# A change to a kernel

A Trainium2 kernel in Tile for eight cores. Each change is traced through the code before it is run; then its result is given, and at the end why.

## The inputs

From the reference program:

~~~python
kernel_name = 'mk_seq_postln_d1_jaxref_r8_d3b959'
~~~

The reference program's inputs, by name, type and shape, before any split over the cores:

~~~text
L0_attn_x: bfloat16 [16, 512, 128]
L0_attn_wq: bfloat16 [128, 1024]
L0_attn_wk_down: bfloat16 [128, 64]
L0_attn_wv_down: bfloat16 [128, 64]
L0_attn_wk_up: bfloat16 [32, 128]
L0_attn_wv_up: bfloat16 [32, 128]
L0_attn_wo: bfloat16 [1024, 128]
L0_ffn_w1_w: bfloat16 [512, 128]
L0_ffn_w1_s: bfloat16 [512]
L0_ffn_w2_w: bfloat16 [512, 128]
L0_ffn_w2_s: bfloat16 [512]
L0_ffn_h1_w: bfloat16 [512, 512]
L0_ffn_h1_s: bfloat16 [512]
L0_ffn_h2_w: bfloat16 [512, 512]
L0_ffn_h2_s: bfloat16 [512]
L0_ffn_w3_w: bfloat16 [128, 512]
L0_ffn_w3_s: bfloat16 [128]
~~~

## The kernel

This version passes the check below.

~~~python
import concourse.bass as bass
import concourse.tile as tile
from concourse import mybir
from concourse.libnrt import (
    PhysicalAddress,
    get_dma_mask_from_physical,
    logical_to_physical_core_id,
)
from concourse.masks import make_identity
BF = mybir.dt.bfloat16
F32 = mybir.dt.float32
ACT = mybir.ActivationFunctionType
ALU = mybir.AluOpType
ET = mybir.EngineType
X = mybir.AxisListType.X
def input_shard_spec():
    return {"L0_attn_x": (("core_a", "core_b", "hbm"), None, None)}
def kernel(tc, ins, outs):
    nc = tc.nc
    out = outs[0]
    x = ins["L0_attn_x"]
    B, T, D, H, G, L = 2, 512, 128, 8, 2, 32
    SC = 128 ** -0.5
    from contextlib import ExitStack
    with ExitStack() as es:
        cp = es.enter_context(tc.tile_pool(name="const", bufs=1))
        wk = es.enter_context(tc.tile_pool(name="work", bufs=2))
        big = es.enter_context(tc.tile_pool(name="big", bufs=2, space=bass.MemoryType.PSUM))
        sm = es.enter_context(tc.tile_pool(name="sm", bufs=4, space=bass.MemoryType.PSUM))
        def ct(shape, dt, name):
            return cp.tile(shape, dt, name=name)
        x_nat = [ct([128, 4, 128], BF, f"xn{b}") for b in range(B)]
        wq_all = ct([128, 1024], BF, "wq")
        wq = [wq_all[:, 0:512], wq_all[:, 512:1024]]
        wku = ct([32, 128], BF, "wku")
        wvu = ct([32, 128], BF, "wvu")
        wkd = ct([128, 64], BF, "wkd")
        wvd = ct([128, 64], BF, "wvd")
        wo = ct([128, 8, 128], BF, "wo")
        w1 = ct([128, 4, 128], BF, "w1")
        w2 = ct([128, 4, 128], BF, "w2")
        h1 = ct([128, 4, 512], BF, "h1")
        h2 = ct([128, 4, 512], BF, "h2")
        w3 = ct([128, 512], BF, "w3")
        sc_bf = ct([128, 17], BF, "scbf")
        sy, sa = nc.sync, nc.scalar
        sy.dma_start(out=x_nat[0][:], in_=x[0].rearrange("(p t) d -> p t d", t=4))
        sa.dma_start(out=wkd[:], in_=ins["L0_attn_wk_down"][:, :])
        sy.dma_start(out=wq[0], in_=ins["L0_attn_wq"][:, 0:512])
        sa.dma_start(out=wku[:], in_=ins["L0_attn_wk_up"][:, :])
        sy.dma_start(out=wvd[:], in_=ins["L0_attn_wv_down"][:, :])
        sy.dma_start(out=wq[1], in_=ins["L0_attn_wq"][:, 512:1024])
        sy.dma_start(out=x_nat[1][:], in_=x[1].rearrange("(p t) d -> p t d", t=4))
        sy.dma_start(out=wvu[:], in_=ins["L0_attn_wv_up"][:, :])
        sy.dma_start(out=w1[:], in_=ins["L0_ffn_w1_w"].rearrange("(p t) i -> p t i", t=4))
        sy.dma_start(out=w2[:], in_=ins["L0_ffn_w2_w"].rearrange("(p t) i -> p t i", t=4))
        sy.dma_start(out=h1[:], in_=ins["L0_ffn_h1_w"].rearrange("(p t) i -> p t i", t=4))
        for k, nm in enumerate(["w1_s", "w2_s", "h1_s", "h2_s"]):
            sy.dma_start(out=sc_bf[:, 4 * k:4 * k + 4], in_=ins["L0_ffn_" + nm].rearrange("(p t) -> p t", t=4))
        sy.dma_start(out=sc_bf[:, 16:17], in_=ins["L0_ffn_w3_s"].rearrange("(p t) -> p t", t=1))
        sy.dma_start(out=wo[:], in_=ins["L0_attn_wo"].rearrange("(h e) m -> e h m", h=8))
        sy.dma_start(out=h2[:], in_=ins["L0_ffn_h2_w"].rearrange("(p t) i -> p t i", t=4))
        sy.dma_start(out=w3[:], in_=ins["L0_ffn_w3_w"][:, :])
        warm = ct([128, 512], BF, "warm")
        nc.vector.memset(warm[:], 0.0)
        ident = ct([128, 128], BF, "ident")
        make_identity(nc, ident[:])
        wps = sm.tile([128, 512], F32, name="wps", tag="sm")
        def keep_warm(n, w=128):
            for _ in range(n):
                nc.tensor.matmul(wps[:, 0:w], lhsT=warm[:, 0:128], rhs=warm[:, 0:w], start=True, stop=True)
        V = ct([128, B, 4, G, 33], BF, "V")
        nc.gpsimd.memset(V[:, :, :, :, 32:33], 1.0)
        nhalf = ct([128, 4], F32, "nhalf")
        nc.gpsimd.memset(nhalf[:], -0.5)
        s_f = ct([128, 17], F32, "sf")
        def evac(eng, dst, src):
            if eng == "a":
                nc.scalar.copy(dst, src)
            else:
                nc.vector.tensor_copy(dst, src)
        def transpose4(dst, srcs, np_=128, eng="v"):
            ps = sm.tile([128, 4, 128], BF, name="tp", tag="sm")
            for k, s in enumerate(srcs):
                nc.tensor.transpose(ps[:, k, 0:np_], s, ident[0:np_, 0:np_])
            evac(eng, dst, ps[:, 0:len(srcs), 0:np_])
        xT_all = ct([128, B, 512], BF, "xT")
        xT = [xT_all[:, b, :] for b in range(B)]
        def do_xT(b, engs="vv"):
            xv = xT[b].rearrange("d (p t) -> d t p", t=4)
            pss = [sm.tile([128, 2, 128], BF, name="tpx", tag="sm") for _ in range(2)]
            for t in range(4):
                nc.tensor.transpose(pss[t // 2][:, t % 2, :], x_nat[b][:, t, :], ident[:])
            for hf in range(2):
                evac(engs[hf], xv[:, 2 * hf:2 * hf + 2, :], pss[hf][:])
        wkdT = ct([32, G, 128], BF, "wkdT")
        Wk = ct([128, G, 128], BF, "Wk")
        def do_wkdT():
            ps = sm.tile([32, G, 128], BF, name="pswk", tag="sm")
            for g in range(G):
                nc.tensor.transpose(ps[:, g, :], wkd[:, 32 * g:32 * g + 32], ident[:])
            nc.vector.tensor_copy(wkdT[:], ps[:])
        def do_Wk(eng="v"):
            ps = sm.tile([128, G, 128], F32, name="psW", tag="sm")
            for g in range(G):
                nc.tensor.matmul(ps[:, g, :], lhsT=wkdT[:, g, :], rhs=wku[:], start=True, stop=True)
            evac(eng, Wk[:], ps[:])
        qT = [[ct([128, 4, 512], BF, "qT00")]]
        kT = [[ct([128, 512], BF, "kT00")]]
        def do_k(b, g, eng="v"):
            ps = sm.tile([128, 512], F32, name="psk", tag="sm")
            nc.tensor.matmul(ps[:], lhsT=Wk[:, g, :], rhs=xT[b], start=True, stop=True)
            evac(eng, kT[b][g][:], ps[:])
        def do_q(b, g, h, eng="v"):
            ps = sm.tile([128, 512], F32, name="psq", tag="sm")
            nc.tensor.matmul(ps[:], lhsT=wq[g][:, 128 * h:128 * h + 128], rhs=xT[b], start=True, stop=True)
            evac(eng, qT[b][g][:, h, :], ps[:])
        wqT = ct([128, 8, 128], BF, "wqT")
        wkuT = ct([128, 1, 32], BF, "wkuT")
        A = [ct([128, 128], BF, f"A{g}") for g in range(G)]
        wkr = ct([128, G, 4, 32], BF, "wkr")
        qa = {(b, g): ct([128, 512], BF, f"qa{b}{g}") for b, g in [(0, 1), (1, 0), (1, 1)]}
        kr = {k: ct([128, 512], BF, f"kr{k[0]}{k[1]}") for k in qa}
        def do_wqT(g, eng="v"):
            transpose4(wqT[:, 4 * g:4 * g + 4, :], [wq[g][:, 128 * k:128 * k + 128] for k in range(4)], eng=eng)
        def do_A(g, eng="v"):
            ps = sm.tile([128, 128], F32, name="psA", tag="sm")
            for h in range(4):
                nc.tensor.matmul(ps[:, 32 * h:32 * h + 32], lhsT=wqT[:, 4 * g + h, :], rhs=wkuT[:, 0, :], start=True, stop=True)
            evac(eng, A[g][:], ps[:])
        def do_kr(b, g, eng="v"):
            ps = sm.tile([128, 512], F32, name="psk", tag="sm")
            nc.tensor.matmul(ps[:], lhsT=wkr[:, g, :, :].rearrange("d c l -> d (c l)"), rhs=xT[b], start=True, stop=True)
            evac(eng, kr[b, g][:], ps[:])
        def do_qa(b, g, eng="v"):
            ps = sm.tile([128, 512], F32, name="psq", tag="sm")
            nc.tensor.matmul(ps[:], lhsT=A[g][:], rhs=xT[b], start=True, stop=True)
            evac(eng, qa[b, g][:], ps[:])
        def do_v(b):
            ps = sm.tile([128, 4, G, 32], F32, name="psv", tag="sm")
            for j in range(4):
                nc.tensor.matmul(ps[:, j, :, :].rearrange("p g l -> p (g l)"), lhsT=xT[b][:, 128 * j:128 * j + 128], rhs=wvd[:], start=True, stop=True)
            nc.vector.tensor_copy(V[:, b, :, :, 0:32], ps[:])
        ynT = [[ct([128, 512], BF, f"ynT{b}{g}") for g in range(G)] for b in range(B)]
        halves = [(b, g, hp) for b in range(B) for g in range(G) for hp in range(2)]
        WID = [512, 384, 384]
        P = {}
        def score(k, jj):
            b, g, hp = halves[k]
            if hp == 0:
                P[b, g, jj] = wk.tile([128, 4, WID[jj]], BF, name=f"P{jj}")
            pt = P[b, g, jj]
            ps = big.tile([128, 2, 512], F32, name="ps", tag="big")
            for j, o in ([(jj, 0)] if jj < 2 else [(2, 0), (3, 256)]):
                for c in range(2):
                    h = 2 * hp + c
                    if (b, g) == (0, 0):
                        lhsT, rhs = kT[b][g][:, 128 * j:128 * j + 128], qT[b][g][:, h, 128 * j:512]
                    else:
                        rows = slice(32 * h, 32 * h + 32)
                        lhsT, rhs = kr[b, g][rows, 128 * j:128 * j + 128], qa[b, g][rows, 128 * j:512]
                    nc.tensor.matmul(ps[:, c, o:o + 512 - 128 * j], lhsT=lhsT, rhs=rhs, start=True, stop=True)
            nc.scalar.activation(pt[:, 2 * hp:2 * hp + 2, :], ps[:, :, 0:WID[jj]], ACT.Exp, scale=SC)
            if jj < 2:
                v = pt[:, 2 * hp:2 * hp + 2, 0:128]
                pat = [[0, 2], [1, 128]]
                nc.gpsimd.affine_select(out=v, in_=v, pattern=pat, compare_op=ALU.is_ge, fill=0.0, base=0, channel_multiplier=-1)
            else:
                for o in (0, 256):
                    v = pt[:, 2 * hp:2 * hp + 2, o:o + 128]
                    nc.gpsimd.affine_select(out=v, in_=v, pattern=[[0, 2], [1, 128]], compare_op=ALU.is_ge, fill=0.0, base=0, channel_multiplier=-1)
        YN = {}
        YP = {}
        RS = ct([128, 64], F32, "RS")
        ND = {(k, r): 2 if k < 4 else 4 for k in range(7) for r in ((0, 1, 2), (3,))}
        def pv_mm(k, rows):
            b, g, hp = halves[k]
            if k not in YP:
                yb = sm.tile([128, 512], F32, name="yp", tag="sm")
                YP[k] = yb[:, 0:264].rearrange("p (i c l) -> p i c l", i=4, c=2), yb
            yp, yb = YP[k]
            for _ in range(ND.get((k, rows), 0)):
                nc.tensor.matmul(yb[:, 384:512], lhsT=warm[:, 0:128], rhs=warm[:, 0:128], start=True, stop=True)
            for i in rows:
                for c in range(2):
                    for j in range(i + 1):
                        jj = min(j, 2)
                        o = 128 * (i - j) + (256 if j == 3 else 0)
                        nc.tensor.matmul(yp[:, i, c, :], lhsT=P[b, g, jj][:, 2 * hp + c, o:o + 128],
                                         rhs=V[:, b, j, g, :], start=(j == 0), stop=(j == i))
        def pv_norm(k):
            b, g, hp = halves[k]
            if hp == 0:
                YN[b, g] = wk.tile([128, 4, 4, 32], BF, name="yn")
            yp = YP[k][0]
            rs = RS[:, 8 * k:8 * k + 8].rearrange("p (i c o) -> p i c o", i=4, o=1)
            nc.vector.reciprocal(rs, yp[:, :, :, 32:33])
            nc.vector.tensor_tensor(YN[b, g][:, :, 2 * hp:2 * hp + 2, :], yp[:, :, :, 0:32], rs.broadcast_to([128, 4, 2, 32]), ALU.mult)
        def pva(k):
            pv_mm(k, (0, 1, 2))
        def pvb(k):
            pv_mm(k, (3,))
            pv_norm(k)
        def pv(k):
            pva(k)
            pvb(k)
        def yT(b, g):
            tp = sm.tile([128, 4, 128], BF, name="tpy", tag="sm")
            for i in range(4):
                nc.tensor.transpose(tp[:, i, :], YN[b, g][:, i, :, :].rearrange("p h l -> p (h l)"), ident[:])
            nc.vector.tensor_copy(ynT[b][g][:], tp[:].rearrange("p i q -> p (i q)"))
        Bm = ct([128, G, 128], BF, "Bm")
        wvuT = ct([128, 1, 32], BF, "wvuT")
        def do_Bm0():
            transpose4(wvuT[:], [wvu[:]], 32)
        def do_Bm1():
            ps = sm.tile([128, G, 128], F32, name="psB", tag="sm")
            for g in range(G):
                for h in range(4):
                    nc.tensor.matmul(ps[32 * h:32 * h + 32, g, :], lhsT=wvuT[:, 0, :], rhs=wo[:, 4 * g + h, :], start=True, stop=True)
            nc.vector.tensor_copy(Bm[:], ps[:])
        def ln_stats(ps, n, how, into=None):
            st = wk.tile([128, 4, 6], F32, name="st")
            ve = wk.tile([128, 4], F32, name="ve")
            if into is None:
                into = wk.tile([128, 4, 2], F32, name="mv"), wk.tile([128, 4], F32, name="rstd")
            mv, rstd = into
            for t in range(n):
                nc.vector.bn_stats(st[:, t, :], ps[:, t, :])
            for t in range(n):
                nc.vector.bn_aggr(mv[:, t, :], st[:, t, :])
            nc.vector.tensor_scalar(ve[:, 0:n], mv[:, 0:n, 1], 1e-5, None, ALU.add)
            if how == "pool":
                nc.gpsimd.tensor_tensor(rstd[:, 0:n], ve[:, 0:n], nhalf[:, 0:n], ALU.pow)
            else:
                nc.scalar.activation(rstd[:, 0:n], ve[:, 0:n], ACT.Sqrt)
                nc.vector.reciprocal(rstd[:, 0:n], rstd[:, 0:n])
            return ps, n, mv, rstd
        def ln_apply(dst, st):
            ps, n, mv, rstd = st
            for t in range(n):
                nc.vector.tensor_scalar(dst[:, t, :], ps[:, t, :], mv[:, t, 0:1], rstd[:, t:t + 1], ALU.subtract, ALU.mult)
        LN = {}
        z = [ct([128, 4, 128], BF, f"z{b}") for b in range(B)]
        zT = [ct([128, 4, 128], BF, f"zT{b}") for b in range(B)]
        PSO = {}
        def wo_mm(b, ts):
            if b not in PSO:
                PSO[b] = sm.tile([128, 4, 128], F32, name="pso", tag="sm")
            for t in ts:
                nc.tensor.matmul(PSO[b][:, t, :], lhsT=xT[b].rearrange("c (p t) -> c t p", t=4)[:, t, :], rhs=ident[:], start=True, stop=False)
                for g in range(G):
                    nc.tensor.matmul(PSO[b][:, t, :], lhsT=ynT[b][g][:].rearrange("c (p t) -> c t p", t=4)[:, t, :], rhs=Bm[:, g, :],
                                     start=False, stop=(g == 1))
        def wo_ln(b, into=None):
            LN[b] = ln_stats(PSO[b], 4, "pool", into)
        def do_zT(b, eng="v"):
            transpose4(zT[b][:], [z[b][:, t, :] for t in range(4)], eng=eng)
        w1T = ct([128, 4, 128], BF, "w1T")
        w2T = ct([128, 4, 128], BF, "w2T")
        h1T = ct([128, 4, 4, 128], BF, "h1T")
        h2T = ct([128, 4, 4, 128], BF, "h2T")
        w3T = ct([128, 4, 128], BF, "w3T")
        w3s = ct([128, 512], BF, "w3s")
        def do_scales():
            nc.gpsimd.tensor_copy(s_f[:], sc_bf[:])
            nc.gpsimd.tensor_scalar(w3s[:], w3[:], s_f[:, 16:17], None, ALU.mult)
        def do_w12(i, eng="v"):
            d, s = [(w1T, w1), (w2T, w2)][i]
            transpose4(d[:], [s[:, t, :] for t in range(4)], eng=eng)
        def do_h(hT, hn, ob, eng="v"):
            v = hn[:, ob, :].rearrange("o (p t) -> o t p", t=4)
            transpose4(hT[:, :, ob, :], [v[:, t, :] for t in range(4)], eng=eng)
        def do_w3(eng="v"):
            v = w3s[:].rearrange("o (p t) -> o t p", t=4)
            transpose4(w3T[:], [v[:, t, :] for t in range(4)], eng=eng)
        hA = [ct([128, 4, 512], BF, f"hA{b}") for b in range(B)]
        hB = [ct([128, 4, 512], BF, f"hB{b}") for b in range(B)]
        hC = [ct([128, 4, 512], BF, f"hC{b}") for b in range(B)]
        L0 = {}
        def ffn0_mm(b, t, pool, papb=None):
            zz = zT[b][:].rearrange("d t p -> d (t p)")
            if papb:
                pa, pb = papb
            elif pool is big:
                ps = big.tile([128, 2, 512], F32, name="pab", tag="big")
                pa, pb = ps[:, 0, :], ps[:, 1, :]
            else:
                pa = sm.tile([128, 512], F32, name="pa", tag="sm")[:]
                pb = sm.tile([128, 512], F32, name="pb", tag="sm")[:]
            nc.tensor.matmul(pa, lhsT=w1T[:, t, :], rhs=zz, start=True, stop=True)
            nc.tensor.matmul(pb, lhsT=w2T[:, t, :], rhs=zz, start=True, stop=True)
            g1 = wk.tile([128, 512], BF, name="g1")
            nc.scalar.activation(g1[:], pa, ACT.Silu, scale=s_f[:, t:t + 1])
            L0[b, t] = pb, g1
        def ffn0_gate(b, t):
            pb, g1 = L0[b, t]
            nc.vector.scalar_tensor_tensor(hA[b][:, t, :], pb, s_f[:, 4 + t:5 + t], g1[:], ALU.mult, ALU.mult)
        HP = {}
        def ffn_mm(b, src, hT, op):
            ps = HP[b, op] = big.tile([128, 2, 512], F32, name="psh", tag="big")
            for c in range(2):
                for t in range(4):
                    nc.tensor.matmul(ps[:, c, :], lhsT=hT[:, t, 2 * op + c, :], rhs=src[:, t, :], start=(t == 0), stop=(t == 3))
        def ffn_act(b, dst, so, op):
            for c in range(2):
                ob = 2 * op + c
                nc.scalar.activation(dst[:, ob, :], HP[b, op][:, c, :], ACT.Gelu, scale=s_f[:, so + ob:so + ob + 1])
        def ffn_s(b, src, dst, hT, so, c0, c1, obs):
            for ob in obs:
                ps = sm.tile([128, c1 - c0], F32, name="pss", tag="sm")
                for t in range(4):
                    nc.tensor.matmul(ps[:], lhsT=hT[:, t, ob, :], rhs=src[:, t, c0:c1], start=(t == 0), stop=(t == 3))
                nc.scalar.activation(dst[:, ob, c0:c1], ps[:], ACT.Gelu, scale=s_f[:, so + ob:so + ob + 1])
        def ffn_h(b, src, dst, hT, so, c0=0, c1=512, ops=(0, 1)):
            for op in ops:
                ps = big.tile([128, 2, 512], F32, name="psh", tag="big")
                for c in range(2):
                    ob = 2 * op + c
                    for t in range(4):
                        nc.tensor.matmul(ps[:, c, 0:c1 - c0], lhsT=hT[:, t, ob, :], rhs=src[:, t, c0:c1], start=(t == 0), stop=(t == 3))
                for c in range(2):
                    ob = 2 * op + c
                    nc.scalar.activation(dst[:, ob, c0:c1], ps[:, c, 0:c1 - c0], ACT.Gelu, scale=s_f[:, so + ob:so + ob + 1])
        onec = ct([128, 1], BF, "onec")
        nc.gpsimd.memset(onec[:], 1.0)
        okt = ct([128, 64], BF, "okt")
        nokt = ct([1, 1], F32, "nokt")
        bad = ct([1, 1], mybir.dt.int32, "bad")
        kS = ct([128, 512], BF, "kS")
        yS = ct([128, 4, B * 256], BF, "yS")
        def guard_elem():
            t1 = wk.tile([128, 64], F32, name="t1")
            nc.vector.tensor_scalar(t1[:], RS[:], 1e25, None, ALU.is_le)
            nc.vector.scalar_tensor_tensor(okt[:], RS[:], 1e-30, t1[:], ALU.is_ge, ALU.mult)
        def guard_count():
            ps = sm.tile([1, 64], F32, name="psg", tag="sm")
            nc.tensor.matmul(ps[:], lhsT=onec[:], rhs=okt[:], start=True, stop=True)
            nc.vector.reduce_sum(nokt[:], ps[:], axis=X)
            nc.vector.tensor_scalar(bad[:], nokt[:], 8191.5, None, ALU.is_lt)
        sS = ct([128, 512], F32, "sS")
        pS = ct([128, 512], BF, "pS")
        ptS = ct([128, 4, 128], BF, "ptS")
        qS = ct([128, 512], BF, "qS")
        mS = ct([128, 2], F32, "mS")
        def slow_attention(f0, f1, tp):
            with tc.For_i(0, B) as b, tc.For_i(0, G) as g:
                xb = xT_all[:, bass.ds(b, 1), :].rearrange("d o q -> d (o q)")
                nc.tensor.matmul(f0[:], lhsT=Wk[:, bass.ds(g, 1), :].rearrange("d o e -> d (o e)"), rhs=xb, start=True, stop=True)
                nc.vector.tensor_copy(kS[:], f0[:])
                with tc.For_i(0, 4) as h:
                    nc.tensor.matmul(f0[:], lhsT=wq_all[:, bass.ds(g * 512 + h * 128, 128)], rhs=xb, start=True, stop=True)
                    nc.vector.tensor_copy(qS[:], f0[:])
                    for i in range(4):
                        w = 128 * i + 128
                        nc.tensor.matmul(f0[:, 0:w], lhsT=qS[:, w - 128:w], rhs=kS[:, 0:w], start=True, stop=True)
                        nc.vector.tensor_scalar(sS[:, 0:w], f0[:, 0:w], SC, None, ALU.mult)
                        nc.gpsimd.affine_select(out=sS[:, w - 128:w], in_=sS[:, w - 128:w], pattern=[[-1, 128]], compare_op=ALU.is_ge,
                                                fill=-3e38, base=0, channel_multiplier=1)
                        nc.vector.reduce_max(mS[:, 0:1], sS[:, 0:w], axis=X)
                        nc.vector.tensor_scalar(sS[:, 0:w], sS[:, 0:w], mS[:, 0:1], None, ALU.subtract)
                        nc.scalar.activation(pS[:, 0:w], sS[:, 0:w], ACT.Exp)
                        for j in range(i + 1):
                            nc.tensor.transpose(tp[:, j, :], pS[:, 128 * j:128 * j + 128], ident[:])
                        nc.vector.tensor_copy(ptS[:, 0:i + 1, :], tp[:, 0:i + 1, :])
                        for j in range(i + 1):
                            nc.tensor.matmul(f1[:, 0:33], lhsT=ptS[:, j, :], rhs=V[:, bass.ds(b, 1), j, bass.ds(g, 1), :].rearrange("p o u l -> p (o u l)"),
                                             start=(j == 0), stop=(j == i))
                        nc.vector.reciprocal(mS[:, 1:2], f1[:, 32:33])
                        nc.vector.tensor_scalar(yS[:, i, bass.ds(b * 256 + g * 128 + h * 32, 32)], f1[:, 0:32], mS[:, 1:2], None, ALU.mult)
        def slow_path():
            f0, f1 = [sm.tile([128, 512], F32, name=f"f{k}", tag="sm") for k in range(2)]
            tp = sm.tile([128, 4, 128], BF, name="tpS", tag="sm")
            slow_attention(f0, f1, tp)
            for b in range(B):
                for g in range(G):
                    for i in range(4):
                        nc.tensor.transpose(tp[:, i, :], yS[:, i, 256 * b + 128 * g:256 * b + 128 * g + 128], ident[:])
                    nc.vector.tensor_copy(ynT[b][g][:], tp[:].rearrange("p i q -> p (i q)"))
            PSO[0] = f1[:].rearrange("p (t m) -> p t m", t=4)
            wo_mm(0, (0, 1, 2, 3))
            wo_ln(0)
            ln_apply(z[0], LN[0])
            for t in range(4):
                nc.tensor.transpose(tp[:, t, :], z[0][:, t, :], ident[:])
            nc.vector.tensor_copy(zT[0][:], tp[:])
            for t in range(4):
                ffn0_mm(0, t, None, (f0[:], f1[:]))
                ffn0_gate(0, t)
            wo_mm(1, (0, 1, 2, 3))
        ob_ = [ct([128, 4, 128], BF, f"o{b}") for b in range(B)]
        PS3 = {}
        def ffn3(b, t0, t1):
            ps = PS3[b, t0] = sm.tile([128, t1 - t0, 128], F32, name="ps3", tag="sm")
            for t in range(t0, t1):
                nc.tensor.matmul(ps[:, t - t0, :], lhsT=zT[b][:, t, :], rhs=ident[:], start=True, stop=False)
                for kb in range(4):
                    nc.tensor.matmul(ps[:, t - t0, :], lhsT=hC[b][:, kb, 128 * t:128 * t + 128], rhs=w3T[:, kb, :], start=False, stop=(kb == 3))
        def ln3(b, t0, t1, how):
            LN[b, t0] = ln_stats(PS3[b, t0], t1 - t0, how)
        recv = ct([128, B, 8, 512], BF, "recv")
        ov = out.rearrange("(r b) (p t) d -> b p r (t d)", b=B, t=4)
        chunks = [(0, 0, 512), (1, 0, 256), (1, 256, 512)]
        def gather(cc, cs):
            for arm in tc.SwitchCoreId([ET.Pool, ET.SP]):
                rank = arm.logical % 8
                base = arm.logical - rank
                par = arm.node_id_4 & 1
                if rank == 0:
                    n = 0
                    for r in range(1, 8):
                        n += bin(get_dma_mask_from_physical(
                            logical_to_physical_core_id(base + r, par, trn_type="TRN2"), arm.pa.phys)).count("1")
                    if cs[0] == 0:
                        cc.wait_entry_barrier(synchronizes=[recv[:]])
                    for c in cs:
                        b, f0, f1 = chunks[c]
                        nc.sync.dma_start(out=ov[b, :, 0, f0:f1], in_=ob_[b][:].rearrange("p t d -> p (t d)")[:, f0:f1])
                        cc.wait_inc(cc.sems[c], n, acquire=[recv[:, b, :, f0:f1]])
                        nc.sync.dma_start(out=ov[b, :, 1:8, f0:f1], in_=recv[:, b, 1:8, f0:f1])
                else:
                    tgt = PhysicalAddress.from_phys(logical_to_physical_core_id(base, par, trn_type="TRN2"))
                    mask = get_dma_mask_from_physical(arm.pa.phys, tgt.phys)
                    for c in cs:
                        b, f0, f1 = chunks[c]
                        cc.remote_dma(recv[:, b, rank, f0:f1], ob_[b][:].rearrange("p t d -> p (t d)")[:, f0:f1], remote_sem=cc.sems[c],
                                      pid=tgt.pnc, routing_id=tgt.rid, dma_engine_mask=mask)
        with tc.collective(replica_groups=[list(range(8))], shared_outs=[recv[:]], sems=len(chunks)) as cc, \
                tc.manual_schedule(engines={ET.PE, ET.Activation, ET.DVE, ET.Pool}):
            keep_warm(4, 512)
            do_xT(0, "av")
            do_wkdT()
            keep_warm(2)
            do_q(0, 0, 0, "v")
            do_Wk("a")
            do_q(0, 0, 1, "v")
            do_k(0, 0, "a")
            keep_warm(4)
            nc.gpsimd.tensor_copy(wkr[:], wkd[:].rearrange("d (g o l) -> d g o l", g=2, o=1).broadcast_to([128, 2, 4, 32]))
            F = {
                0: lambda: (do_q(0, 0, 2), do_q(0, 0, 3, "a")),
                1: lambda: (transpose4(wkuT[:], [wku[:]], 32), do_wqT(1)),
                2: lambda: (do_A(1), do_kr(0, 1)),
                3: lambda: (do_v(0), do_qa(0, 1)),
                4: lambda: pva(0),
                5: lambda: pvb(0),
                6: lambda: (do_xT(1), do_wqT(0)),
                7: lambda: pva(1),
                8: lambda: (pvb(1), do_A(0)),
                9: lambda: (do_kr(1, 0), yT(0, 0)),
                10: lambda: (do_qa(1, 0), do_v(1)),
                11: lambda: (pva(2), do_scales()),
                12: lambda: (pvb(2), do_w12(0), do_Bm0()),
                13: lambda: pva(3),
                14: lambda: pvb(3),
                15: lambda: (do_kr(1, 1), do_qa(1, 1)),
                16: lambda: (yT(0, 1), do_Bm1()),
                17: lambda: wo_mm(0, (0, 1)),
                18: lambda: (wo_mm(0, (2, 3)), wo_ln(0)),
                19: lambda: do_w12(1),
                20: lambda: pva(4),
                21: lambda: (pvb(4), ln_apply(z[0], LN[0])),
                22: lambda: pva(5),
                23: lambda: (pvb(5), do_zT(0)),
            }
            for k in range(8):
                for jj in range(3):
                    score(k, jj)
                    F[3 * k + jj]()
            ffn0_mm(0, 0, big)
            pv_mm(6, (0, 1, 2))
            pv_mm(6, (3,))
            ffn0_mm(0, 1, big)
            pv_mm(7, (0, 1, 2, 3))
            ffn0_gate(0, 0)
            pv_norm(6)
            ffn0_gate(0, 1)
            do_h(h1T, h1, 0, "a")
            ffn0_mm(0, 2, big)
            yT(1, 0)
            pv_norm(7)
            guard_elem()
            ffn0_mm(0, 3, big)
            do_h(h1T, h1, 1, "a")
            ffn0_gate(0, 2)
            yT(1, 1)
            guard_count()
            ffn0_gate(0, 3)
            wo_mm(1, (0, 1, 2, 3))
            do_h(h1T, h1, 2, "a")
            do_h(h1T, h1, 3, "a")
            flag = nc.values_load(bad[0:1, 0:1], engines=[ET.PE, ET.Activation, ET.DVE, ET.Pool, ET.SP], min_val=0, max_val=1)
            with tc.If(flag > 0, preferred_fallthrough_block=False):
                slow_path()
            wo_ln(1)
            ffn_mm(0, hA[0], h1T, 0)
            ffn_act(0, hB[0], 8, 0)
            do_h(h2T, h2, 0)
            do_h(h2T, h2, 1)
            ln_apply(z[1], LN[1])
            ffn_mm(0, hA[0], h1T, 1)
            ffn_act(0, hB[0], 8, 1)
            do_h(h2T, h2, 2)
            do_h(h2T, h2, 3)
            do_zT(1)
            do_w3("a")
            ffn0_mm(1, 0, sm)
            ffn0_mm(1, 1, sm)
            ffn0_gate(1, 0)
            ffn0_gate(1, 1)
            ffn_mm(0, hB[0], h2T, 0)
            ffn0_mm(1, 2, sm)
            ffn0_mm(1, 3, sm)
            ffn0_gate(1, 2)
            ffn0_gate(1, 3)
            ffn_mm(0, hB[0], h2T, 1)
            ffn_act(0, hC[0], 12, 0)
            ffn_act(0, hC[0], 12, 1)
            ffn_s(1, hA[1], hB[1], h1T, 8, 0, 256, (0, 1, 2, 3))
            ffn3(0, 0, 4)
            ln3(0, 0, 4, "pool")
            ffn_s(1, hA[1], hB[1], h1T, 8, 256, 512, (0, 1, 2, 3))
            ln_apply(ob_[0], LN[0, 0])
            gather(cc, [0])
            ffn_s(1, hB[1], hC[1], h2T, 12, 0, 256, (0, 1, 2, 3))
            ffn_s(1, hB[1], hC[1], h2T, 12, 256, 512, (0, 1))
            ffn3(1, 0, 2)
            ln3(1, 0, 2, "pool")
            ffn_s(1, hB[1], hC[1], h2T, 12, 256, 512, (2, 3))
            ln_apply(ob_[1][:, 0:2, :], LN[1, 0])
            ffn3(1, 2, 4)
            ln3(1, 2, 4, "act")
            ln_apply(ob_[1][:, 2:4, :], LN[1, 2])
            gather(cc, [1, 2])
~~~

## The check

Each version is built for the chip and then run in the instruction-level simulator with its race detector on. The run must end, and the outputs must be finite and agree with the reference within bounds. A version can fail by a data race, a semaphore race, a deadlock, NaN or inf, wrong values, a read of memory that it has not written, or a refusal by the build. The simulator fills memory that was never written with NaN and refuses most reads of bytes that still belong to an earlier tile. Tile gives a tile its slot at its first write; tiles of one tag take their slots in the order in which the code first writes them, while other ready work may be reordered; a deadlock over slots is found when the kernel is built. The race detector takes semaphore waits and drains, with what follows from them, as order. Queue order serves between TensorE's matmuls and transposes, except in the row-tile case below; on another engine it does not order a compute instruction's write after an earlier compute instruction's read, whatever the distance. It also counts as data races, when nothing orders them, two engines on one PSUM bank and 32-partition quadrant, reads included; two matmuls from different row tiles of one tiling mode into one bank and quadrant; and two Pool instructions in which different Q7 cores both read or both write the same 16 partitions, the cores being counted from each operand's start partition. A wait on an engine's compute instruction covers its earlier compute instructions. Most reads of SBUF or PSUM bytes last written under another tensor's name are refused, padding included.

## Change 1, to the kernel above

~~~diff
--- before.py
+++ after.py
@@ -71,8 +71,8 @@
                 nc.tensor.matmul(wps[:, 0:w], lhsT=warm[:, 0:128], rhs=warm[:, 0:w], start=True, stop=True)
         V = ct([128, B, 4, G, 33], BF, "V")
         nc.gpsimd.memset(V[:, :, :, :, 32:33], 1.0)
-        nhalf = ct([128, 4], F32, "nhalf")
-        nc.gpsimd.memset(nhalf[:], -0.5)
+        eps = ct([128, 1], F32, "eps")
+        nc.gpsimd.memset(eps[:], 1e-5)
         s_f = ct([128, 17], F32, "sf")
         def evac(eng, dst, src):
             if eng == "a":
@@ -221,7 +221,6 @@
             nc.vector.tensor_copy(Bm[:], ps[:])
         def ln_stats(ps, n, how, into=None):
             st = wk.tile([128, 4, 6], F32, name="st")
-            ve = wk.tile([128, 4], F32, name="ve")
             if into is None:
                 into = wk.tile([128, 4, 2], F32, name="mv"), wk.tile([128, 4], F32, name="rstd")
             mv, rstd = into
@@ -229,11 +228,10 @@
                 nc.vector.bn_stats(st[:, t, :], ps[:, t, :])
             for t in range(n):
                 nc.vector.bn_aggr(mv[:, t, :], st[:, t, :])
-            nc.vector.tensor_scalar(ve[:, 0:n], mv[:, 0:n, 1], 1e-5, None, ALU.add)
             if how == "pool":
-                nc.gpsimd.tensor_tensor(rstd[:, 0:n], ve[:, 0:n], nhalf[:, 0:n], ALU.pow)
+                nc.gpsimd.tensor_scalar(rstd[:, 0:n], mv[:, 0:n, 1], 1e-5, -0.5, ALU.add, ALU.pow)
             else:
-                nc.scalar.activation(rstd[:, 0:n], ve[:, 0:n], ACT.Sqrt)
+                nc.scalar.activation(rstd[:, 0:n], mv[:, 0:n, 1], ACT.Sqrt, bias=eps[:, 0:1])
                 nc.vector.reciprocal(rstd[:, 0:n], rstd[:, 0:n])
             return ps, n, mv, rstd
         def ln_apply(dst, st):
@@ -400,7 +398,7 @@
             LN[b, t0] = ln_stats(PS3[b, t0], t1 - t0, how)
         recv = ct([128, B, 8, 512], BF, "recv")
         ov = out.rearrange("(r b) (p t) d -> b p r (t d)", b=B, t=4)
-        chunks = [(0, 0, 512), (1, 0, 256), (1, 256, 512)]
+        chunks = [(0, 0, 512, 0, 128), (1, 0, 256, 0, 128), (1, 256, 512, 0, 64), (1, 256, 512, 64, 128)]
         def gather(cc, cs):
             for arm in tc.SwitchCoreId([ET.Pool, ET.SP]):
                 rank = arm.logical % 8
@@ -414,16 +412,16 @@
                     if cs[0] == 0:
                         cc.wait_entry_barrier(synchronizes=[recv[:]])
                     for c in cs:
-                        b, f0, f1 = chunks[c]
-                        nc.sync.dma_start(out=ov[b, :, 0, f0:f1], in_=ob_[b][:].rearrange("p t d -> p (t d)")[:, f0:f1])
-                        cc.wait_inc(cc.sems[c], n, acquire=[recv[:, b, :, f0:f1]])
-                        nc.sync.dma_start(out=ov[b, :, 1:8, f0:f1], in_=recv[:, b, 1:8, f0:f1])
+                        b, f0, f1, p0, p1 = chunks[c]
+                        nc.sync.dma_start(out=ov[b, p0:p1, 0, f0:f1], in_=ob_[b][:].rearrange("p t d -> p (t d)")[p0:p1, f0:f1])
+                        cc.wait_inc(cc.sems[c], n, acquire=[recv[p0:p1, b, :, f0:f1]])
+                        nc.sync.dma_start(out=ov[b, p0:p1, 1:8, f0:f1], in_=recv[p0:p1, b, 1:8, f0:f1])
                 else:
                     tgt = PhysicalAddress.from_phys(logical_to_physical_core_id(base, par, trn_type="TRN2"))
                     mask = get_dma_mask_from_physical(arm.pa.phys, tgt.phys)
                     for c in cs:
-                        b, f0, f1 = chunks[c]
-                        cc.remote_dma(recv[:, b, rank, f0:f1], ob_[b][:].rearrange("p t d -> p (t d)")[:, f0:f1], remote_sem=cc.sems[c],
+                        b, f0, f1, p0, p1 = chunks[c]
+                        cc.remote_dma(recv[p0:p1, b, rank, f0:f1], ob_[b][:].rearrange("p t d -> p (t d)")[p0:p1, f0:f1], remote_sem=cc.sems[c],
                                       pid=tgt.pnc, routing_id=tgt.rid, dma_engine_mask=mask)
         with tc.collective(replica_groups=[list(range(8))], shared_outs=[recv[:]], sems=len(chunks)) as cc, \
                 tc.manual_schedule(engines={ET.PE, ET.Activation, ET.DVE, ET.Pool}):
@@ -523,12 +521,22 @@
             ln_apply(ob_[0], LN[0, 0])
             gather(cc, [0])
             ffn_s(1, hB[1], hC[1], h2T, 12, 0, 256, (0, 1, 2, 3))
-            ffn_s(1, hB[1], hC[1], h2T, 12, 256, 512, (0, 1))
+            ffn_s(1, hB[1], hC[1], h2T, 12, 256, 512, (0,))
             ffn3(1, 0, 2)
             ln3(1, 0, 2, "pool")
-            ffn_s(1, hB[1], hC[1], h2T, 12, 256, 512, (2, 3))
+            ffn_s(1, hB[1], hC[1], h2T, 12, 256, 512, (1, 2, 3))
             ln_apply(ob_[1][:, 0:2, :], LN[1, 0])
-            ffn3(1, 2, 4)
-            ln3(1, 2, 4, "act")
-            ln_apply(ob_[1][:, 2:4, :], LN[1, 2])
-            gather(cc, [1, 2])
+            ps2 = [sm.tile([128, 1, 128], F32, name="ps3", tag="sm") for _ in range(2)]
+            for kbs in ((-1, 0, 1, 2), (3,)):
+                for k in range(2):
+                    t = 2 + k
+                    for kb in kbs:
+                        if kb < 0:
+                            nc.tensor.matmul(ps2[k][:, 0, :], lhsT=zT[1][:, t, :], rhs=ident[:], start=True, stop=False)
+                        else:
+                            nc.tensor.matmul(ps2[k][:, 0, :], lhsT=hC[1][:, kb, 128 * t:128 * t + 128], rhs=w3T[:, kb, :], start=False, stop=(kb == 3))
+            lna = ln_stats(ps2[0], 1, "pool")
+            lnb = ln_stats(ps2[1], 1, "act")
+            ln_apply(ob_[1][:, 2:3, :], lna)
+            ln_apply(ob_[1][:, 3:4, :], lnb)
+            gather(cc, [1, 2, 3])
~~~

### Trace

**Step 1. The hunks, in order.**
- `nhalf` ([128,4] F32, const) goes; `eps` ([128,1] F32, const) comes, with a Pool memset of 1e-5.
- `ln_stats` loses the work tile `ve` and the DVE add. The "pool" arm becomes one Pool `tensor_scalar` with add and pow; the other arm takes Sqrt of `mv` with `bias=eps[:, 0:1]`.
- `chunks` grows from three 3-tuples to four 5-tuples with partition bounds; `sems=len(chunks)` becomes 4.
- `gather` slices `ov`, `ob_`, `recv` and the acquire region by `p0:p1`.
- The tail moves output block 1 of one `ffn_s` to after `ffn3(1, 0, 2)`. It replaces `ffn3(1, 2, 4)` by two tiles `ps2` of tag "sm", with two stats and two applies, then `gather(cc, [1, 2, 3])`.

**Step 2. Names.** Is `nhalf` or `ve` still read? Both were used only inside `ln_stats`, and each of those lines is replaced. `LN[1, 2]` and `PS3[1, 2]` are no longer made, and their only reader, the old last `ln_apply`, is gone. The tail loop assigns `t`, `k` and `kb`; the helpers that use these names take them as parameters or loop over their own, and the `F` lambdas have already run.

**Step 3. The Pool arm.** `nc.gpsimd.tensor_scalar(rstd[:, 0:n], mv[:, 0:n, 1], 1e-5, -0.5, ALU.add, ALU.pow)` computes (var + 1e-5)^-0.5, the same expression as before. Both operands are SBUF, F32, shape [128, n], so the skill's ban on GpSimd access to PSUM is not touched. The input steps two elements, 8 bytes, along the partition. Is pow legal here? The passing code runs pow on Pool in a `tensor_tensor`, and a Pool `tensor_scalar` with mult in `do_scales`; the Trainium skill does not say that the combination is barred. A small doubt about the builder remains.

The writer of `mv[:, t, 1]` is DVE `bn_aggr` for every t below n, under the same tile. Tile records that cross-engine dependency. Both Pool operands start at partition 0, so each core touches its own 16 partitions.

**Step 4. The ACT arm.** ACTIVATE computes func(scale·in + bias), so Sqrt(var + 1e-5) follows, then the DVE reciprocal. `eps` is [128,1] F32 in SBUF, a per-partition pointer bias, filled in full by the Pool memset before any reader is traced. Is the input complete? For n = 1, `mv[:, 0:1, 1]` is written by the single `bn_aggr`. The reciprocal in place on `rstd` crosses ACT to DVE and is a tracked read after write.

**Step 5. Work slots, bufs=2.** Tags "st", "mv" and "rstd" are taken near the end by `LN[0,0]`, `LN[1,0]`, `lna`, `lnb`.
- `lna` takes the slot of `LN[0,0]`, whose last reader is `ln_apply(ob_[0], ...)`, well earlier.
- `lnb` takes the slot of `LN[1,0]`, whose last reader is `ln_apply(ob_[1][:, 0:2, :], LN[1, 0])`, issued on DVE before either new stats call.

Does `lnb` hit `lna`, still waiting to be applied? With two slots they sit apart. The DVE order is stats a, stats b, reciprocal b, apply a, apply b. The reciprocal waits on ACT, which waits on stats b, and apply a waits on Pool, which waits on stats a. No cycle closes.

In the slow path, `wo_ln(0)` and its apply complete inside the `If`; `wo_ln(1)` follows. Dropping `ve` removes one tile from each call and adds no holder.

**Step 6. PSUM slots of "sm".** Four one-bank slots. From the moved line on, the first writes are: pss for ob 0, `ps3` for (1,0,2), pss for ob 1, ob 2, ob 3, then `ps2[0]`, `ps2[1]`. If the slots pass in rotation, ob 0 has X0, `ps3` X1, ob 1 X2, ob 2 X3, ob 3 X0, `ps2[0]` X1, `ps2[1]` X2.
- X0 frees after the Gelu of ob 0, already issued on ACT.
- X1 frees after `ln_apply` of `LN[1, 0]`, on DVE before the new stats. That apply needs Pool's rstd, which needs bn_aggr.
- X2 frees after the Gelu of ob 1.

Does any release depend on an instruction behind the tile that awaits it? At worst PE stalls at `ps2[0]` until DVE applies; DVE needs `ps3` complete, and those matmuls sit earlier on PE. This closes without a deadlock.

**Step 7. Accumulation groups.** The loop by hand: for kbs (-1,0,1,2), k=0 issues the identity matmul with `start=True`, then kb 0, 1, 2; k=1 does the same; for (3,), each k issues kb=3 with `stop=True`. Two groups are open together. The skill warns that a second first-matmul in one bank and quadrant clears the other group's bits. Here `ps2[0]` and `ps2[1]` are separate PSUM tiles, each padded to a bank, so `start` on `ps2[1]` cannot reach `ps2[0]`. Each group sums zT plus four kb products, as `ffn3` does.

Are the inputs written? t=2 reads `hC[1][:, kb, 256:384]` and t=3 reads 384:512. Obs 0 to 3 over columns 256:512 are produced by the `(0,)` call and the `(1, 2, 3)` call, both before. `ffn3(1, 0, 2)` reads columns 0:256, filled by the previous full call; moving ob 1 does not affect it.

DVE reads the bank of `ps2[0]` after its kb=3 matmul while PE may still write `ps2[1]`: different banks, so no collision.

**Step 8. Output halves.** `ln_apply(ob_[1][:, 2:3, :], lna)` writes t=2, and `3:4` with `lnb` writes t=3. In the flattened (t d), those are 256:384 and 384:512, which is chunks 2 and 3's `f0:f1`. All 128 partitions are written by each apply, so both partition halves depend on both applies.

**Step 9. Chunks and semaphores.** Chunk 2 covers partitions 0:64 and chunk 3 covers 64:128 of columns 256:512; the union equals the old chunk 2. Sender: `remote_dma(recv[p0:p1, b, rank, f0:f1], ob_[b]...[p0:p1, f0:f1], remote_sem=cc.sems[c], ...)`, both [64, 256], the same partitions on both sides. Each c has its own semaphore, so increments of chunk 3 cannot meet the wait of chunk 2.

Is n still right? n sums the popcounts of the seven senders' masks and does not depend on shape. The skill says the completion count comes from engines and that SWDGE posts from all of them whatever the transfer shape; `remote_dma`'s internals are not printed. 64 rows divide by any power-of-two engine count as 128 do. A mask width that divides 128 but not 64 would have to be 128, which is impossible.

`acquire=[recv[p0:p1, b, :, f0:f1]]` contains the following read `recv[p0:p1, b, 1:8, f0:f1]`, so no byte is read without its own wait. A chunk 3 write landing while SP reads chunk 2 touches other partitions. Slot 0 of `recv` is unread.

**Step 10. Entry barrier.** `if cs[0] == 0` still fires only in the first call, before any wait, and it names all of `recv`, covering chunks 1 to 3. Output coverage: chunk 0 for b=0; chunks 1 to 3 for b=1; all 128 partitions and 512 columns of ranks 0 and 1:8.

**Step 11. Weighing.** No fault was met. The riskiest new access is the split `recv` read for chunk 3, closed by `cc.wait_inc(cc.sems[c], n, acquire=[recv[p0:p1, b, :, f0:f1]])` with its own semaphore. The remaining doubts are the Pool add-pow form at build and the unseen increment count of a 64-partition remote DMA. The forecast is a pass.

Verdict before the run: it passes the check (chance of passing: 86 in 100).

### Result

The version was refused by the build.

~~~text
AssertionError: tensor_scalar on nc.gpsimd: op0=add and op1=pow must each be one of bypass, add, subtract, mult, max, min, is_equal, is_gt, is_ge, is_le, is_lt, the Pool engine's TENSOR_SCALAR op set (neuron-cc: NCC_IXCG966 "Instruction engine check failed (Pool)"; a bit-vector op pair is a Vector-engine-only form there, NCC_IBIR766). not_equal and the bit-vector ops run on nc.vector.tensor_scalar; divide, pow, mod and abs_max on neither engine's tensor_scalar
~~~

## Trying a fix

The message says that `op0=add` and `op1=pow` of a `tensor_scalar` on `nc.gpsimd` must each be in the Pool engine's printed set. `add` is in it; `pow` is not, and the message adds that pow runs on neither engine's `tensor_scalar`. The only such call is the change's new "pool" arm of `ln_stats`, with `1e-5, -0.5, ALU.add, ALU.pow`. It replaced a DVE add and a Pool `tensor_tensor` with `ALU.pow` against `nhalf`, a form that the passing kernel builds with. The other Pool `tensor_scalar`, in `do_scales`, uses mult and is allowed. A repair that keeps pow on Pool has to raise to -0.5 through the Pool `tensor_tensor`, which needs `nhalf` back. The add can stay on Pool as a single allowed op written into `rstd`, so `ve` and the DVE add stay removed.

~~~diff
--- before.py
+++ after.py
@@ -72,4 +72,6 @@
         V = ct([128, B, 4, G, 33], BF, "V")
         nc.gpsimd.memset(V[:, :, :, :, 32:33], 1.0)
+        nhalf = ct([128, 4], F32, "nhalf")
+        nc.gpsimd.memset(nhalf[:], -0.5)
         eps = ct([128, 1], F32, "eps")
         nc.gpsimd.memset(eps[:], 1e-5)
@@ -230,5 +232,6 @@
                 nc.vector.bn_aggr(mv[:, t, :], st[:, t, :])
             if how == "pool":
-                nc.gpsimd.tensor_scalar(rstd[:, 0:n], mv[:, 0:n, 1], 1e-5, -0.5, ALU.add, ALU.pow)
+                nc.gpsimd.tensor_scalar(rstd[:, 0:n], mv[:, 0:n, 1], 1e-5, None, ALU.add)
+                nc.gpsimd.tensor_tensor(rstd[:, 0:n], rstd[:, 0:n], nhalf[:, 0:n], ALU.pow)
             else:
                 nc.scalar.activation(rstd[:, 0:n], mv[:, 0:n, 1], ACT.Sqrt, bias=eps[:, 0:1])
~~~

Pool now runs only an add `tensor_scalar` and the pow `tensor_tensor` of the passing kernel. Both write `rstd` from partition 0, so each Q7 core keeps its own 16 partitions, and Tile tracks the dependency between them. `nhalf` covers n up to 4 and holds 16 bytes per partition. The in-place pow is elementwise. The main risk is a fault that the build refusal hid, most likely in the 64-partition remote copies or their count n; the tail's slots appear to close. Chance of passing: 83 in 100.

The patched version passed the check.

The run confirms that Pool `tensor_scalar` with `add` alone and Pool `tensor_tensor` with pow, in place on `rstd`, both build. It also bears out the forecast: the check found no second fault behind the refusal. It was not run on a chip. The patch cures the fault. It gives up the single fused instruction and the removal of `nhalf`, while `ve` and the DVE add stay out. No other place needs mending.

## Why change 1 failed

The deciding rule comes from the message: an op is accepted by instruction and engine together, and pow lies outside what `tensor_scalar` takes. Before the change, pow stood in a `tensor_tensor`, with `nhalf` as its second operand, and that protected the line. The refusal comes at the first call of `ln_stats` with `how == "pool"`, in program order `wo_ln(0)` under key 18 of `F`, so the new tail was not reached.

On a chip. The build refuses this version, so no program exists and nothing reaches a chip.

The trace in hindsight. Step 3 went wrong. It asked "Is pow legal here?" and answered from two neighbours: pow in a Pool `tensor_tensor` and mult in a Pool `tensor_scalar` in `do_scales`. Neither shows pow inside a `tensor_scalar`. It leaned further on having met no rule against the combination, which is no evidence that the builder takes it. The diff did show a warning: the removed code spent a whole [128, 4] constant, `nhalf`, to feed pow to `tensor_tensor`, where a scalar -0.5 would have served if `tensor_scalar` took pow. That was a hint, not proof; the op set itself was in the message, not in the code.

Step 11 named this form as a doubt but ranked the `recv` split as riskiest. Step 9's argument about the mask width holds: the only divisor of 128 that does not divide 64 is 128 itself, and the Trainium skill, in its page on DMA bandwidth and descriptors, caps the engines at 16. The patched version keeps the `recv` split and passed. Step 2 has a small slip: the old last `ln_apply` was the only reader of `LN[1, 2]`, but `PS3[1, 2]` was read by `ln3(1, 2, 4, "act")`, which the change also removes, so nothing follows from it.

To carry over. When a change moves an op into another instruction or onto another engine, alone or fused with a second op, check each op against the set that this instruction accepts on that engine. Pow accepted in a Pool `tensor_tensor` says nothing about `tensor_scalar`.
